# A change to a kernel

A Trainium2 kernel in raw Bass. Each change is traced through the code before it is run; then its result is given, and at the end why.

## The inputs

From the reference program:

~~~python
kernel_name = 'mk_flamingo_gated_d2_seqx_r4_d6b766'
~~~

The reference program's inputs, by name, type and shape:

~~~text
x: float32 [2, 1024, 256]
ctx_1024: float32 [2, 77, 256]
mask_BxS2_bk0: bool [2, 77]
g_xattn: float32 [2]
g_ffn: float32 [2]
L0_xattn_ln_x_g: float32 [256]
L0_xattn_ln_x_b: float32 [256]
L0_xattn_ln_l_g: float32 [256]
L0_xattn_ln_l_b: float32 [256]
L0_xattn_q_gamma: float32 [64]
L0_xattn_k_gamma: float32 [64]
L0_xattn_W_q: float32 [256, 256]
L0_xattn_W_kv: float32 [256, 512]
L0_xattn_W_out: float32 [256, 256]
L0_xattn_b_out: float32 [256]
L0_ffn_W_fc: float32 [1024, 256]
L0_ffn_W_proj: float32 [256, 1024]
L1_xattn_Wq: float32 [256, 1024]
L1_xattn_bq: float32 [1024]
L1_xattn_Wk: float32 [256, 1024]
L1_xattn_bk: float32 [1024]
L1_xattn_Wv: float32 [256, 1024]
L1_xattn_bv: float32 [1024]
L1_xattn_Wo: float32 [1024, 256]
L1_xattn_bo: float32 [256]
L1_xattn_ln_gamma: float32 [256]
L1_xattn_ln_beta: float32 [256]
L1_ffn_Wr: float32 [256, 8]
L1_ffn_br: float32 [8]
L1_ffn_ln_g: float32 [256]
L1_ffn_ln_b: float32 [256]
L1_ffn_W1: float32 [8, 256, 1024]
L1_ffn_b1: float32 [8, 1024]
L1_ffn_W2: float32 [8, 1024, 256]
L1_ffn_b2: float32 [8, 256]
~~~

## The kernel

This version passes the check below. Parts that the changes do not touch are left out, as marked.

~~~python
from contextlib import ExitStack
import numpy as np
import concourse.bass as bass
from concourse import mybir
F32 = mybir.dt.float32
F32R = mybir.dt.float32r
U8 = mybir.dt.uint8
U32 = mybir.dt.uint32
I32 = mybir.dt.int32
ALU = mybir.AluOpType
ACT = mybir.ActivationFunctionType
AX = mybir.AxisListType
ds = bass.ds
P = 128
B, S, D = 2, 1024, 256
KC = D // P
NT = B * S // P
GT = 4
GN = GT * P
NG = NT // GT
BG = NG // B
C = 77
H0, E0 = 4, 64
KEYS = S + C
KPAD = KEYS + 1
KT = S // P + 1
# ... lines 27 to 29 left out
HK = H1 * C
HC = -(-HK // P)
E = 8
ROW = D + 4
# ... lines 34 to 39 stand in the diff
def spike_edges(steps=5, beta=0.9, threshold=1.0):
    f = np.float32
# ... lines 42 to 48 left out
    for n in range(1, steps + 1):
        lo, hi = f(0), f(4)
        while np.nextafter(lo, hi) < hi:
            mid = f((lo + hi) / 2)
            lo, hi = (mid, hi) if spikes(mid) < n else (lo, mid)
# ... lines 54 to 72 left out
    def __init__(self, eng, sem, base=0):
        self.eng, self.sem, self.base, self.n = eng, sem, base, 0
# ... lines 75 to 82 left out
def layers_kernel(nc, t):
    ctx = ExitStack()
    floats = {}
    def sb(where, name, shape, dt=F32):
        floats[id(where)] = floats.get(id(where), 0) + 8 * -(-int(np.prod(shape[1:])) // 8)
        return where.enter_context(nc.sbuf_tensor(name, shape, dt))
    sem = lambda name: ctx.enter_context(nc.semaphore(name))
    PS = ctx.enter_context(nc.psum_tensor("PS", [P, 8, 512], F32))
    PSf = PS[:].rearrange("p k n -> p (k n)")
    XR = sb(ctx, "XR", [P, NT, ROW])
    X = XR[:, :, 0:D]
    ident = sb(ctx, "ident", [P, P])
    ones33 = sb(ctx, "ones33", [33, P], F32R)
# ... lines 96 to 98 left out
    minus_half = sb(ctx, "minus_half", [P, 32])
# ... lines 100 to 112 left out
    fill = sb(ctx, "fill", [P, ROW])
# ... lines 114 to 117 left out
    expert_of = sb(ctx, "expert_of", [P, SLOTS], I32)
    leg = sb(ctx, "leg", [P, KC])
# ... lines 120 to 131 stand in the diff
    lnlg = sb(att, "lnlg", [P, KC])
    lnlb = sb(att, "lnlb", [P, KC])
    lnxg = sb(att, "lnxg", [P, KC])
# ... lines 135 to 157 stand in the diff
    keysT = sb(late, "keysT", [P, FC, B, 2, C])
    vwn = sb(late, "vwn", [C, H1, D])
    Zf = Z[:].rearrange("p s d -> p (s d)")
    ctxT = Zf[:, 0:KC * B * C].rearrange("p (k b c) -> p k b c", k=KC, b=B)
    bqz = Zf[:, KC * B * C:KC * B * C + FC * 33].rearrange("p (c n) -> p c n", c=FC)
# ... lines 163 to 236 left out
    sems = lambda names: [sem(name) for name in names.split()]
    (ctx_in, wts_in, vec_in, l1_in, moe_in, fold_in, vwo_done, vwo_read, ffn_in, vw_in, cross_in, w1_in, w2_in,
# ... lines 239 to 256 stand in the diff
     lif_step, lif_done) = sems(
         "g_bn g_stats rsg_var g_rstd g_z g_zT g_zT_ready h_done relu_ready h_ready y_done lif_step "
         "lif_done")
    (c_bn, c_stats, c_var, c_rstd, c_z, c_zT, c_zT_ready, c_zT_low, c_zb, x_beta, sc_done, c_max, sc_read,
     pexp_ready, c_sum, pnorm_ready, tp_done, tp_act, pvc_done, res_ready, r_bn, r_stats, r_var, r_rstd,
     r_own, x3_ready, x3_copied, x3T_done, x3T_ready, lg_done, lg_ready, x3_stats, x3_meanvar, x3_var,
     x3_once) = sems(
# ... lines 264 to 268 left out
    (e_z, e_zT, e_zT_ready, g1_done, he_act, he_dve, heT_done, heT_act, heT_dve, e_token, e_biased, g2_done,
     oe_ready) = sems(
# ... lines 271 to 275 left out
    out_rows = [sem(f"out_rows{k}") for k in range(2)]
    VECS = 12
# ... lines 278 to 284 stand in the diff
        for g in range(NG):
            dve.wait_ge(x_in[g], 16)
            for i in range(GT * g, GT * g + GT):
                own.add(dve.bn_stats(stats[:, i, :], X[:, i, :]))
# ... lines 289 to 321 left out
        own = Count(pool, pool_own)
# ... lines 323 to 335 left out
    def normalize(dve, b, u):
# ... lines 337 to 339 left out
        for s in range(GT if u < BG else 1):
            row = X[:, b * (S // P) + GT * u + s, :] if u < BG else ctxn[:, b, :]
            at = b * (S // P) + GT * u + s if u < BG else b + NT
# ... lines 343 to 345 left out
    def dve_project(dve, b):
        item = lambda i: b * ITEMS + i
        normalize(dve, b, 0)
        for i in range(ITEMS + 2):
            p = i % 2
            if i < ITEMS:
                dve.wait_ge(sq_ready, item(i) + 1)
                dve.tensor_reduce(ssum[:, p, :], sq[:, p, :].rearrange("p (h e) -> p h e", e=E0), AX.X, ALU.add) \
                   .then_inc(ssum_ready, 1)
# ... lines 355 to 374 stand in the diff
                h = 2 * H0
                rows = PS[:, 2 + i % 3, :].rearrange("p (h e) -> p h e", e=E0)
                dve.tensor_tensor(qk2[:, p, :, :, :], rows.unsqueeze(2).to_broadcast([P, h, 2, E0]),
                                  rrms[:, p, :].unsqueeze(2).unsqueeze(3).to_broadcast([P, h, 2, E0]), ALU.mult) \
                   .then_inc(qk2_ready, 1)
            if i == 0 or i == GT:
                normalize(dve, b, 1 + i // GT)
    def act_project(act, b):
        item = lambda i: b * ITEMS + i
        def scale_rows(u):
            act.wait_ge(zT_done, UNITS * b + u + 1)
            n, g, c = (GN, lnlg, lnlb) if u < BG else (P, lnxg, lnxb)
            for k in range(KC):
                last = act.activation(lnT[:, k, 0:n], PS[:, k, 0:n], ACT.Identity, bias=c[:, k:k + 1],
                                      scale=g[:, k:k + 1])
            last.then_inc(lnT_ready, 1)
        scale_rows(0)
        for i in range(ITEMS + 2):
            p = i % 2
            if i < ITEMS:
# ... lines 395 to 402 stand in the diff
                scale_rows(2)
            if i >= 2:
# ... lines 405 to 421 stand in the diff
                row = X[:, b * (S // P) + GT * g + s, :]
                last = pool.tensor_tensor(row, row, boutb[:], ALU.add)
            last.then_inc(bias_added, 1)
    def pe_project(pe, b):
        item = lambda i: b * ITEMS + i
        def turn_rows(u):
            pe.wait_ge(z_ready, UNITS * b + u + 1)
            if u > 0:
                pe.wait_ge(lnT_ready, UNITS * b + u)
# ... lines 431 to 433 left out
            last.then_inc(zT_done, 1)
        def qkv(i):
            s, p = i % GT, i % 2
            pe.wait_ge(lnT_ready, UNITS * b + i // GT + 1)
            if i >= 3:
                pe.wait_ge(qk2_ready, item(i) - 2)
            for k in range(KC):
                last = pe.matmul(PS[:, 2 + i % 3, :], lnT[:, k, s * P:s * P + P], wqkv[:, k, 0:2 * D],
# ... lines 442 to 448 stand in the diff
            last.then_inc(v_done, 1)
        def turn_heads(i):
            pe.wait_ge(qk2_ready, item(i) + 1)
            if i >= 1:
                pe.wait_ge(low_ready, item(i))
# ... lines 454 to 456 left out
            last.then_inc(qkT_done, 1)
        turn_rows(0)
        for i in range(ITEMS + 2):
            if i < ITEMS:
                qkv(i)
            if i == 3 or i == 7:
# ... lines 463 to 670 stand in the diff
        for k in range(KC):
            for b in range(B):
                last = pe.transpose(PS[:, k0, (k * B + b) * P:(k * B + b) * P + P], ctxn[:, b, k * P:k * P + P], ident[:])
        bank.filled(last)
        for c2 in range(0, FC, 2):
            k0 = bank.to_fill()
            for c in range(2):
                for k in range(KC):
                    at = (c * KC + k) * P
# ... lines 680 to 682 left out
        for w in (wk1, wv1):
            for c in range(FC):
                k0 = bank.to_fill()
# ... lines 686 to 705 left out
        for k in range(KC):
            for c4 in range(0, FC, 4):
                k0 = bank.to_fill()
# ... lines 709 to 711 left out
        for c2 in range(0, FC, 2):
            k0 = bank.to_fill()
            for c in range(2):
                for k in range(KC):
                    at = (c * KC + k) * P
# ... lines 717 to 720 left out
    def act_fold(act):
        vw_bank = Ring(act, vwo_done, vwo_read, VWO_BANKS)
        for b in range(B):
            if b > 0:
                act.wait_ge(vw_out[b - 1], 16)
            for h in range(H1):
                k0 = vw_bank.to_read()
# ... lines 728 to 735 stand in the diff
        bank.read(dve.tensor_copy(ctxT[:].rearrange("p k b c -> p (k b) c"),
                                  PS[:, k0, :].rearrange("p (a n) -> p a n", n=P)[:, :, 0:C]))
        for c2 in range(0, FC, 2):
            k0 = bank.to_read()
            bank.read(dve.tensor_copy(wqT[:, c2:c2 + 2, :], PS[:, k0, :].rearrange("p (c n) -> p c n", c=2)))
# ... lines 741 to 744 left out
        for c in range(FC):
            k0 = bank.to_read()
            for a in range(2):
                lo = slice(a * E0, a * E0 + E0)
# ... lines 749 to 751 left out
        for c in range(FC):
            k0 = bank.to_read()
            bank.read(dve.tensor_scalar(valsT[:, c, :, :], PS[:, k0, 0:B * C].rearrange("p (b c) -> p b c", b=B),
                                        bv1[:, c:c + 1], None, ALU.add))
        for c in range(FC):
# ... lines 757 to 763 left out
            k0 = bank.to_read()
            sums = PS[:, k0, 0:2 * B * C].rearrange("p (b n) -> p b n", b=B)
# ... lines 766 to 769 left out
        for k in range(KC):
            for c4 in range(0, FC, 4):
                k0 = bank.to_read()
                high, low = (w[:, k, c4 * P:c4 * P + 4 * P] for w in (wfcH, wfcL))
                own.add(dve.tensor_copy(high, PS[:, k0, :]))
                own.wait()
                bank.read(dve.tensor_tensor(low, PS[:, k0, :], high.bitcast(F32), ALU.subtract))
        for c2 in range(0, FC, 2):
            k0 = bank.to_read()
            bank.read(dve.tensor_copy(wprojT[:, c2:c2 + 2, :], PS[:, k0, :].rearrange("p (c n) -> p c n", c=2)))
# ... lines 780 to 786 stand in the diff
            sp.wait_ge(vwo_read, H1 * b + H1)
            rows = t["vw_rows"][b]
            sp.dma_start(rows.rearrange("(h c) n -> c h n", c=C), vwn[:]).then_inc(vw_out[b], 16)
# ... lines 790 to 924 left out
        def scores(n, b, p):
            pe.wait_ge(c_zT_low, n + 1)
            if exists(n - 1):
                pe.wait_ge(sc_read, 2 * n)
            for i, (c0, c1) in enumerate(SCORES):
                for z, w in ((zcH, kwH), (zcH, kwL), (zcL, kwH)):
                    for k in range(KC):
                        pe.matmul(PS[:, 1 + i, 0:c1 - c0], z[:, p, k * P:k * P + P], w[:, k, b, c0:c1],
                                  start=w is kwH and z is zcH and k == 0, stop=False)
                last = pe.matmul(PS[:, 1 + i, 0:c1 - c0], ones33[:], kc[:, b, c0:c1], start=False, stop=True)
                if i == 0 or i == len(SCORES) - 1:
                    last.then_inc(sc_done, 1)
        def turn_probs(n, p):
            pe.wait_ge(pnorm_ready, 2 * n + 2)
            for c, (c0, c1) in enumerate(ctx_chunks):
                ins = pe.transpose(PS[0:c1 - c0, 4 + c // 4, c % 4 * P:c % 4 * P + P], pc[:, p, c0:c1], ident[:])
            ins.then_inc(tp_done, 1)
        def values(n, b, p):
            if exists(n - 1):
                pe.wait_ge(res_ready, n)
            pe.wait_ge(tp_act, 4 * n + 4)
            for c, (c0, c1) in enumerate(ctx_chunks):
                r = c1 - c0
                ins = pe.matmul(PS[:, 7, 0:D], pcT[0:r, c, :], vw[0:r, b, c, :], start=c == 0, stop=c == HC - 1)
            ins.then_inc(pvc_done, 1)
# ... lines 950 to 1101 left out
        def numerators(n, p, part):
            h0, h1 = PARTS[part]
            act.wait_ge(sc_read, 2 * n + part + 1)
            pr = pc[:, p, h0 * C:h1 * C]
            act.activation(pr, pr, ACT.Exp).then_inc(pexp_ready, 1)
# ... lines 1107 to 1189 left out
    def pool_consts(pool):
        pool.memset(fill[:], NO_TOKEN).then_inc(const_set, 1)
        pool.memset(upper[:], 1.0).then_inc(const_set, 1)
        pool.memset(onesq[:], 1.0).then_inc(const_set, 1)
        pool.iota(iotas[:, 0, 0:E], pattern=[[1, E]], base=-E, channel_multiplier=0,
                  allow_small_or_imprecise_dtypes=True).then_inc(const_set, 1)
        pool.iota(iotas[:, 1, 0:SLOTS], pattern=[[1, SLOTS]], base=0, channel_multiplier=0,
                  allow_small_or_imprecise_dtypes=True).then_inc(const_set, 1)
        pool.iota(iotas[:, 2, 0:NT], pattern=[[P, NT]], base=0, channel_multiplier=1,
                  allow_small_or_imprecise_dtypes=True).then_inc(const_set, 1)
# ... lines 1200 to 1205 stand in the diff
            pool.dma_start(rows[:, n0:n1, :], fill[:].unsqueeze(1).to_broadcast([P, n1 - n0, ROW]))                 .then_inc(out_rows[p], 16)
    flat = lambda v: v.rearrange("p t e -> p (t e)")
    def pe_route(pe):
        pe.wait_ge(x3T_ready, NT)
        pe.wait_ge(sc_read, 2 * NT)
        pe.wait_ge(const_set, 7)
# ... lines 1212 to 1221 left out
        own = Count(dve, route_own)
# ... lines 1223 to 1281 left out
        tiles, at, step = small(1), 2, 1
# ... lines 1283 to 1485 left out
        for lo in (0, E0):
# ... lines 1487 to 1494 left out
        sp_experts(sp)
    @block.gpsimd
# ... lines 1497 to 1502 stand in the diff
                           pattern=[[-1, P]], channel_multiplier=1).then_inc(ident_set, 1)
        pool_norm(pool)
        pool_consts(pool)
        pool.wait_ge(wts_in, 64)
        pool.wait_ge(tanh_ready, 1)
        pool.tensor_scalar(wout[:], wout[:], tg[:, 0:1], None, ALU.mult).then_inc(wout_scaled, 1)
# ... lines 1509 to 1517 stand in the diff
        pool_cross(pool)
        pool_route(pool)
        pool_experts(pool)
    @block.scalar
    def _(act):
        def column(dst, name, k, done=vec_in):
            act.dma_start(dst, t[name].rearrange("(k p) -> p k", k=k),
                          allow_slow_non_contiguous=True).then_inc(done, 16)
        act.dma_start(gates[:, 0:2], t["g_xattn"].partition_broadcast(P)).then_inc(vec_in, 16)
        act.dma_start(gates[:, 2:4], t["g_ffn"].partition_broadcast(P)).then_inc(vec_in, 16)
        act.dma_start(boutb[:], t["L0_xattn_b_out"].partition_broadcast(P)).then_inc(vec_in, 16)
        column(lnlg[:], "L0_xattn_ln_l_g", KC)
        column(lnlb[:], "L0_xattn_ln_l_b", KC)
        column(lnxg[:], "L0_xattn_ln_x_g", KC)
        column(lnxb[:], "L0_xattn_ln_x_b", KC)
# ... lines 1533 to 1539 stand in the diff
        act.dma_start(b1[:], t["L1_ffn_b1"].rearrange("e (c p) -> p e c", p=P),
                      allow_slow_non_contiguous=True).then_inc(moe_in, 16)
# ... lines 1542 to 1548 stand in the diff
        act_ffn(act)
        act_cross(act)
        act_route(act)
        act_experts(act)
    @block.tensor
# ... lines 1554 to 1562 stand in the diff
        pe_ffn(pe)
        pe_cross(pe)
# ... lines 1565 to 1567 left out
    def _(dve):
# ... lines 1569 to 1577 stand in the diff
        dve.memset(ones33[32:33, :].bitcast(F32), 1.0).then_inc(ones_set, 1)
# ... lines 1579 to 1589 stand in the diff
        dve.wait_ge(tg_ready, 1)
# ... lines 1591 to 1615 left out
~~~

## The check

Each version is built for the chip and then run in the instruction-level simulator with its race detector on. The run must end, and the outputs must be finite and agree with the reference within bounds. A version can fail by a data race, a semaphore race, a deadlock, NaN or inf, wrong values, a read of memory that it has not written, or a refusal by the build. The simulator fills memory that was never written with NaN and refuses most reads of bytes that still belong to an earlier tile. The race detector takes semaphore waits and drains, with what follows from them, as order. Queue order serves between TensorE's matmuls and transposes, except in the row-tile case below; on another engine it does not order a compute instruction's write after an earlier compute instruction's read, whatever the distance. It also counts as data races, when nothing orders them, two engines on one PSUM bank and 32-partition quadrant, reads included; two matmuls from different row tiles of one tiling mode into one bank and quadrant; and two Pool instructions in which different Q7 cores both read or both write the same 16 partitions, the cores being counted from each operand's start partition. A wait on an engine's compute instruction covers its earlier compute instructions. Most reads of SBUF or PSUM bytes last written under another tensor's name are refused, padding included.

## Change 1, to the kernel above

~~~diff
--- before.py
+++ after.py
@@ -34,6 +34,8 @@
 GATE, TOKEN, MEAN, ROOT = D, D + 1, D + 2, D + 3
 SLOTS = (B * S - E) // P + E
 NO_TOKEN = 4096.0
+MASKROW = 64
+SHIFT = 96
 LN_EPS = 1e-5
 RMS_EPS = 1e-8
 MASKED = 1e30
@@ -120,12 +122,15 @@
     leb = sb(ctx, "leb", [P, KC])
     b1 = sb(ctx, "b1", [P, E, FC])
     att = ExitStack()
-    QS = sb(att, "QS", [P, BG, H0, GN], F32R)
-    KH = sb(att, "KH", [P, H0, KPAD], F32R)
-    KL = sb(att, "KL", [P, H0, KPAD], F32R)
-    VHL = sb(att, "VHL", [P, KT, H0, 2, E0], F32R)
-    prob = sb(att, "prob", [P, 2, GT, KEYS])
-    OT = sb(att, "OT", [P, 2, GN])
+    QA = sb(att, "QA", [P, BG, H0, GN], F32R)
+    QB = sb(att, "QB", [P, BG, H0, GN], F32R)
+    KA = sb(att, "KA", [P, H0, KPAD], F32R)
+    KB = sb(att, "KB", [P, H0, KPAD], F32R)
+    V = sb(att, "V", [P, KT, H0, E0])
+    NM = sb(att, "NM", [P, 2, 2, SHIFT + GT], F32R)
+    identr = sb(att, "identr", [P, P], F32R)
+    blocks = sb(att, "blocks", [P, GT, P])
+    onecol = sb(att, "onecol", [P, 1])
     wqkv = sb(att, "wqkv", [P, KC, 3 * D])
     wout = sb(att, "wout", [P, H0, D])
     boutb = sb(att, "boutb", [P, D])
@@ -135,23 +140,23 @@
     lnxb = sb(att, "lnxb", [P, KC])
     qgam = sb(att, "qgam", [P, 1])
     kgam = sb(att, "kgam", [P, 1])
-    masku = sb(att, "masku", [1, B, C], U8)
-    maskr = sb(att, "maskr", [1, B, C + 1], F32R)
+    masku = sb(att, "masku", [P, B, C], U8)
     ssum = sb(att, "ssum", [P, 2, 2 * H0])
     rms2 = sb(att, "rms2", [P, 2, 2 * H0])
     rrms = sb(att, "rrms", [P, 2, 2 * H0])
-    nmax = sb(att, "nmax", [P, 2, GT])
-    lsum = sb(att, "lsum", [P, 2, GT])
-    rl = sb(att, "rl", [P, 2, GT])
+    scratch = sb(att, "scratch", [P, 4])
+    rl = sb(att, "rl", [P, 2, 2, GT])
     proj_buffers = ExitStack()
     lnT = sb(proj_buffers, "lnT", [P, KC, GN])
     sq = sb(proj_buffers, "sq", [P, 2, 2 * D])
     qk2 = sb(proj_buffers, "qk2", [P, 2, 2 * H0, 2, E0])
     proj_buffers.close()
     att_buffers = ExitStack()
-    PB = 4
-    PH = sb(att_buffers, "PH", [P, PB, GN], F32R)
-    PL = sb(att_buffers, "PL", [P, PB, GN], F32R)
+    EB = 4
+    EX = sb(att_buffers, "EX", [P, EB, 2, GN])
+    sumP = sb(att_buffers, "sumP", [P, 2, GN])
+    sumD = sb(att_buffers, "sumD", [P, 2, GN])
+    OT = sb(att_buffers, "OT", [P, 2, GN])
     att_buffers.close()
     att.close()
     late = ExitStack()
@@ -239,18 +244,18 @@
      b2_in, scattered) = sems(
          "ctx_in wts_in vec_in l1_in moe_in fold_in vwo_done vwo_read ffn_in vw_in cross_in w1_in w2_in b2_in "
          "scattered")
-    (ident_set, zero_set, half_set, mask_set, ones_set, const_set, tanh_ready, gam_scaled,
+    (ident_set, zero_set, half_set, ones_set, const_set, tanh_ready, gam_scaled,
      wout_scaled, tg_ready, lnb_scaled, waited_pool, waited_dve, dve_own, route_own) = sems(
-         "ident_set zero_set half_set mask_set ones_set const_set tanh_ready gam_scaled "
+         "ident_set zero_set half_set ones_set const_set tanh_ready gam_scaled "
          "wout_scaled tg_ready lnb_scaled waited_pool waited_dve dve_own route_own")
-    (g_zT_low, fold_own, stats_ready, rstd_ready, pool_own, root_in, root_out, z_ready, zT_done, lnT_ready, qkv_done, v_done, v_high, v_low, sq_ready,
-     ssum_ready, rms_mean, rrms_ready, qk2_ready, qkT_done, high_ready, low_ready, bias_added) = sems(
-         "g_zT_low fold_own stats_ready rstd_ready pool_own root_in root_out z_ready zT_done lnT_ready qkv_done v_done v_high v_low sq_ready "
-         "ssum_ready rms_mean rrms_ready qk2_ready qkT_done high_ready low_ready bias_added")
-    (s_done, max_ready, exp_done, t_done, tile_high, tile_low, pv_done, ot_ready, proj_done, rl_ready,
-     proj_added) = sems(
-         "s_done max_ready exp_done t_done tile_high tile_low pv_done ot_ready proj_done rl_ready "
-         "proj_added")
+    (g_zT_low, fold_own, stats_ready, rstd_ready, pool_own, root_in, root_out, z_ready, zT_done, lnT_ready, qkv_done, v_done, v_ready, sq_ready,
+     ssum_ready, rms_mean, rrms_ready, qk2_ready, qkT_done, high_ready, low_ready, keys_ready, bias_added) = sems(
+         "g_zT_low fold_own stats_ready rstd_ready pool_own root_in root_out z_ready zT_done lnT_ready qkv_done v_done v_ready sq_ready "
+         "ssum_ready rms_mean rrms_ready qk2_ready qkT_done high_ready low_ready keys_ready bias_added")
+    (rows_set, s_done, max_ready, shift_done, shift_ready, st_done, exp_done, pv_done, pool_summed,
+     dve_summed, sum_done, rl_ready, ot_ready, proj_done, proj_added) = sems(
+         "rows_set s_done max_ready shift_done shift_ready st_done exp_done pv_done pool_summed "
+         "dve_summed sum_done rl_ready ot_ready proj_done proj_added")
     (fold_done, fold_read, zeroed, kc_high) = sems(
          "fold_done fold_read zeroed kc_high")
     (g_bn, g_stats, rsg_var, g_rstd, g_z, g_zT, g_zT_ready, h_done, relu_ready, h_ready, y_done,
@@ -278,7 +283,8 @@
     ITEMS = S // P + 1
     UNITS = BG + 1
     LAST = ITEMS - 1
-    MP = BG * H0
+    PAIRS0 = BG * H0 // 2
+    PP = PAIRS0 * B
     key_rows = lambda j: P if j < KT - 1 else C
     def dve_norm(dve):
         own = Count(dve, dve_own)
@@ -355,20 +361,17 @@
                 dve.wait_ge(ssum_ready, item(i) + 1)
                 dve.tensor_scalar(rms2[:, p, :], ssum[:, p, :], 1.0 / E0, RMS_EPS ** 2, ALU.mult, ALU.max) \
                    .then_inc(rms_mean, 1)
-                dve.wait_ge(v_high, item(i) + 1)
-                v = PS[:, 5, 0:D].rearrange("p (h e) -> p h e", h=H0)
-                dve.tensor_tensor(VHL[:, i, :, 1, :], v, VHL[:, i, :, 0, :].bitcast(F32), ALU.subtract).then_inc(v_low, 1)
             if i >= 2:
                 j, s = i - 2, (i - 2) % GT
                 dve.wait_ge(high_ready, item(j) + 1)
                 if j < LAST:
-                    low = QS[E0:P, j // GT, :, s * P:s * P + P]
-                    dve.scalar_tensor_tensor(low, PS[E0:P, 6, :].rearrange("p (h n) -> p h n", h=H0), qgam[E0:P, :],
+                    low = QB[0:E0, j // GT, :, s * P:s * P + P]
+                    dve.scalar_tensor_tensor(low, PS[0:E0, 6, :].rearrange("p (h n) -> p h n", h=H0), qgam[0:E0, :],
                                              low.bitcast(F32), ALU.mult, ALU.subtract)
                 w = P if j < LAST else C + 1
-                cols = slice(j * P, j * P + w)
-                dve.scalar_tensor_tensor(KL[:, :, cols], PS[:, 7, :].rearrange("p (h n) -> p h n", h=H0)[:, :, 0:w],
-                                         kgam[:, :], KH[:, :, cols].bitcast(F32), ALU.mult, ALU.subtract) \
+                low = KB[E0:P, :, j * P:j * P + w]
+                dve.scalar_tensor_tensor(low, PS[E0:P, 7, :].rearrange("p (h n) -> p h n", h=H0)[:, :, 0:w],
+                                         kgam[E0:P, :], low.bitcast(F32), ALU.mult, ALU.subtract) \
                    .then_inc(low_ready, 1)
             if i < ITEMS:
                 dve.wait_ge(rrms_ready, item(i) + 1)
@@ -395,8 +398,8 @@
                 act.wait_ge(qkv_done, item(i) + 1)
                 act.activation(sq[:, p, :], PS[:, 2 + i % 3, :], ACT.Square).then_inc(sq_ready, 1)
                 act.wait_ge(v_done, item(i) + 1)
-                act.activation(VHL[:, i, :, 0, :], PS[:, 5, 0:D].rearrange("p (h e) -> p h e", h=H0), ACT.Copy) \
-                   .then_inc(v_high, 1)
+                act.activation(V[:, i, :, :], PS[:, 5, 0:D].rearrange("p (h e) -> p h e", h=H0), ACT.Copy) \
+                   .then_inc(v_ready, 1)
             if i == 3:
                 scale_rows(1)
             if i == 7:
@@ -405,17 +408,24 @@
                 j, s = i - 2, (i - 2) % GT
                 act.wait_ge(qkT_done, item(j) + 1)
                 if j < LAST:
-                    act.activation(QS[:, j // GT, :, s * P:s * P + P], PS[:, 6, :].rearrange("p (h n) -> p h n", h=H0),
-                                   ACT.Copy, scale=qgam[:, :])
+                    queries = PS[:, 6, :].rearrange("p (h n) -> p h n", h=H0)
+                    act.activation(QB[:, j // GT, :, s * P:s * P + P], queries, ACT.Copy, scale=qgam[:, :])
+                    act.activation(QA[0:E0, j // GT, :, s * P:s * P + P], queries[0:E0], ACT.Copy, scale=qgam[0:E0, :])
                 w = P if j < LAST else C + 1
-                act.activation(KH[:, :, j * P:j * P + w],
+                act.activation(KB[:, :, j * P:j * P + w],
                                PS[:, 7, :].rearrange("p (h n) -> p h n", h=H0)[:, :, 0:w],
                                ACT.Copy, scale=kgam[:, :]).then_inc(high_ready, 1)
     def pool_project(pool, b):
-        for i in range(ITEMS):
+        for i in range(ITEMS + 2):
             p = i % 2
-            pool.wait_ge(rms_mean, b * ITEMS + i + 1)
-            pool.tensor_tensor(rrms[:, p, :], rms2[:, p, :], minus_half[:, 0:2 * H0], ALU.pow).then_inc(rrms_ready, 1)
+            if i < ITEMS:
+                pool.wait_ge(rms_mean, b * ITEMS + i + 1)
+                pool.tensor_tensor(rrms[:, p, :], rms2[:, p, :], minus_half[:, 0:2 * H0], ALU.pow).then_inc(rrms_ready, 1)
+            if i >= 2:
+                j = i - 2
+                w = P if j < LAST else C + 1
+                pool.wait_ge(high_ready, b * ITEMS + j + 1)
+                pool.tensor_copy(KA[0:E0, :, j * P:j * P + w], KB[0:E0, :, j * P:j * P + w].bitcast(F32)).then_inc(keys_ready, 1)
         for g in range(BG):
             wait_apart(pool, z_ready, UNITS * b + g + 1, waited_pool)
             for s in range(GT):
@@ -442,7 +452,7 @@
                                  start=k == 0, stop=k == KC - 1)
             last.then_inc(qkv_done, 1)
             if i >= 1:
-                pe.wait_ge(v_low, item(i))
+                pe.wait_ge(v_ready, item(i))
             for k in range(KC):
                 last = pe.matmul(PS[:, 5, 0:D], lnT[:, k, s * P:s * P + P], wqkv[:, k, 2 * D:3 * D],
                                  start=k == 0, stop=k == KC - 1)
@@ -463,208 +473,215 @@
                 turn_rows(1 + i // GT)
             if i >= 2:
                 turn_heads(i - 2)
-    SCORES_AT = (0, 5 * 512 - KPAD)
-    KEY_CHUNKS = []
-    for at in SCORES_AT:
-        cuts = [at] + [c for c in range(512, 5 * 512, 512) if at < c < at + KPAD] + [at + KPAD]
-        KEY_CHUNKS.append([(c0 // 512, c0 % 512, c0 - at, c1 - at) for c0, c1 in zip(cuts, cuts[1:])])
-    SHARED = 2
-    TURNS = []
-    for m in range(MP):
-        order = [0, 1, 2, "out 0", 3, 4, 5, "out 1", 6, 7, 8]
-        TURNS += [(m, x) if isinstance(x, int) else (m - 1, x) for x in order if isinstance(x, int) or m > 0]
-    TURNS += [(MP - 1, "out 0"), (MP - 1, "out 1")]
-    bank_of = lambda m, x: 5 + TURNS.index((m, x)) % 2
+    CHUNKS = ((0, 512), (512, 1024), (1024, KPAD))
+    MAX_AT, ST_AT, PV_AT, OUT_AT = 0, 3, 5, 6
+    SHIFT_AT, SUM_AT = 128, 384
+    POOL_CHUNKS = 6
+    CHUNK_OF_STEP = {1: (0,), 3: (1, 2), 5: (3, 4), 7: (5, 6), 8: (7, 8)}
+    heads_of = lambda j: (2 * (j % 2), 2 * (j % 2) + 1)
+    pool_read = lambda n, c: (POOL_CHUNKS - 1) * n + max(c, 1)
+    dve_read = lambda n, c: 3 * n + (1 if c < KT - 1 else 2)
     def pe_attend(pe, b):
-        def wait_bank(m, x):
-            at = TURNS.index((m, x))
-            if at >= 2:
-                m0, x0 = TURNS[at - 2]
-                if isinstance(x0, int):
-                    pe.wait_ge(tile_low, KT * (MP * b + m0) + x0 + 1)
-                else:
-                    pe.wait_ge(proj_added, GT * (MP * b + m0) + (2 if x0 == "out 0" else 4))
-        def scores(m, s, shared):
-            g, h, p = m // H0, m % H0, s % 2
-            at = GT * m + s
-            if at >= 2:
-                pe.wait_ge(exp_done, GT * MP * b + at - 1)
-            else:
-                pe.wait_ge(low_ready, ITEMS * b + ITEMS)
-                pe.wait_ge(v_low, ITEMS * b + ITEMS)
-            q = QS[:, g, h, s * P:s * P + P]
-            for bank, c, k0, k1 in KEY_CHUNKS[p]:
-                if (bank == SHARED) == shared:
-                    masked = k1 == KPAD
-                    for k in (KH, KL):
-                        last = pe.matmul(PS[:, bank, c:c + k1 - k0], q, k[:, h, k0:k1], start=k is KH,
-                                         stop=k is KL and not masked)
-                    if masked:
-                        c += S - k0
-                        last = pe.matmul(PS[:, bank, c:c + C + 1], ones33[0:1, :], maskr[0:1, b, :], start=False, stop=True)
-            return last
-        def own_scores(m, s):
-            scores(m, s, False)
-        def shared_scores(m, pair):
-            if GT * m + 2 * pair >= 2:
-                pe.wait_ge(exp_done, GT * MP * b + GT * m + 2 * pair)
-            scores(m, 2 * pair, True)
-            scores(m, 2 * pair + 1, True).then_inc(s_done, 1)
-        def project_out(m, half):
-            n, h, x = MP * b + m, m % H0, f"out {half}"
-            wait_bank(m, x)
+        n0 = PAIRS0 * b
+        def row_scores(j, t, at):
+            n, g, h, s = n0 + j, j // 2, heads_of(j)[t // GT], t % GT
+            for k0, k1 in CHUNKS:
+                last = pe.matmul(PS[:, at + k0 // 512, 0:k1 - k0], QA[0:MASKROW + 1, g, h, s * P:s * P + P],
+                                 KA[0:MASKROW + 1, h, k0:k1], start=True, stop=True)
+            last.then_inc(s_done, 1)
+        def turn_shift(j, i):
+            n = n0 + j
+            pe.wait_ge(max_ready, 2 * GT * n + GT * i + GT)
+            pe.matmul(PS[0:SHIFT + GT, MAX_AT + 2, SHIFT_AT + i * P:SHIFT_AT + i * P + P], NM[:, n % 2, i, :], identr[:],
+                      start=True, stop=True).then_inc(shift_done, 1)
+        def key_scores(j, c):
+            n, g, r = n0 + j, j // 2, key_rows(c)
+            for i, h in enumerate(heads_of(j)):
+                if c == 0:
+                    pe.wait_ge(shift_ready, 2 * n + i + 1)
+                if n > n0 or c > 0:
+                    pe.wait_ge(exp_done, 2 * (KT * n + c) - 1 + i)
+                out, cols = PS[0:r, ST_AT + i, :], slice(c * P, c * P + r)
+                pe.matmul(out, KA[0:SHIFT + GT, h, cols], QA[0:SHIFT + GT, g, h, :], start=True, stop=False)
+                pe.matmul(out, KB[:, h, cols], QB[:, g, h, :], start=False, stop=True).then_inc(st_done, 1)
+        def values(j, c):
+            n, r = n0 + j, key_rows(c)
+            if c == 0 and n > 0:
+                pe.wait_ge(ot_ready, n)
+            pe.wait_ge(exp_done, 2 * (KT * n + c) + 2)
+            for i, h in enumerate(heads_of(j)):
+                last = pe.matmul(PS[i * E0:i * E0 + E0, PV_AT, :], V[0:r, c, h, :], EX[0:r, (KT * n + c) % EB, i, :],
+                                 start=c == 0, stop=c == KT - 1)
+            last.then_inc(pv_done, 1)
+        def sums(j):
+            n = n0 + j
+            pe.wait_ge(dve_summed, 3 * n + 3)
+            if n > 0:
+                pe.wait_ge(rl_ready, n)
+            for i in range(2):
+                for s in range(GT):
+                    last = pe.matmul(PS[:, MAX_AT + 2, SUM_AT + i * GT + s:SUM_AT + i * GT + s + 1],
+                                     sumD[:, i, s * P:s * P + P], onecol[:], start=True, stop=True)
+            last.then_inc(sum_done, 1)
+        def project_out(j, half):
+            n = n0 + j
             if half == 0:
                 pe.wait_ge(ot_ready, n + 1)
-                pe.wait_ge(wout_scaled, 1)
+                if n > 0:
+                    pe.wait_ge(proj_added, 2 * GT * n)
+            else:
+                pe.wait_ge(proj_added, 2 * GT * n + GT)
             for s in (2 * half, 2 * half + 1):
-                last = pe.matmul(PS[:, bank_of(m, x), s % 2 * D:s % 2 * D + D], OT[:, m % 2, s * P:s * P + P],
-                                 wout[:, h, :], start=True, stop=True)
+                for i, h in enumerate(heads_of(j)):
+                    lo = slice(i * E0, i * E0 + E0)
+                    last = pe.matmul(PS[:, OUT_AT + i, s % 2 * D:s % 2 * D + D], OT[lo, n % 2, s * P:s * P + P],
+                                     wout[lo, h, :], start=True, stop=True)
             last.then_inc(proj_done, 1)
-        def turn_probs(m, j):
-            n = MP * b + m
-            wait_bank(m, j)
-            for s in range(GT):
-                if j == 0:
-                    pe.wait_ge(exp_done, GT * n + s + 1)
-                last = pe.transpose(PS[0:key_rows(j), bank_of(m, j), s * P:s * P + P],
-                                    prob[:, m % 2, s, j * P:j * P + key_rows(j)], ident[:])
-            last.then_inc(t_done, 1)
-        def values(m, j):
-            n, h, r = MP * b + m, m % H0, key_rows(j)
-            if j == 0 and m > 0:
-                pe.wait_ge(ot_ready, n)
-            at = (KT * m + j) % PB
-            pe.wait_ge(tile_low, KT * n + j + 1)
-            v = VHL[0:r, j, h, :, :].rearrange("p a e -> p (a e)")
-            pe.matmul(PS[:, 7, :], v, PH[0:r, at, :], start=j == 0, stop=False)
-            pe.matmul(PS[:, 7, :], v, PL[0:r, at, :], start=False, stop=j == KT - 1).then_inc(pv_done, 1)
-        for pair in range(2):
-            own_scores(0, 2 * pair)
-            own_scores(0, 2 * pair + 1)
-            shared_scores(0, pair)
-        for m in range(MP):
-            own = (lambda s: own_scores(m + 1, s)) if m + 1 < MP else (lambda s: None)
-            shared = (lambda pair: shared_scores(m + 1, pair)) if m + 1 < MP else (lambda pair: None)
-            out = (lambda half: project_out(m - 1, half)) if m > 0 else (lambda half: None)
-            own(0)
-            turn_probs(m, 0)
-            turn_probs(m, 1)
-            own(1)
-            shared(0)
-            if m > 0:
-                values(m - 1, 7)
-                values(m - 1, 8)
-            turn_probs(m, 2)
-            values(m, 0)
-            out(0)
-            values(m, 1)
-            turn_probs(m, 3)
-            own(2)
-            turn_probs(m, 4)
-            own(3)
-            shared(1)
-            values(m, 2)
-            turn_probs(m, 5)
-            values(m, 3)
-            out(1)
-            turn_probs(m, 6)
-            values(m, 4)
-            turn_probs(m, 7)
-            values(m, 5)
-            turn_probs(m, 8)
-            values(m, 6)
-        values(MP - 1, KT - 2)
-        values(MP - 1, KT - 1)
-        for half in range(2):
-            project_out(MP - 1, half)
+        pe.wait_ge(high_ready, ITEMS * b + ITEMS)
+        pe.wait_ge(keys_ready, ITEMS * b + ITEMS)
+        pe.wait_ge(rows_set, 8 + b + 1)
+        for t in range(2 * GT):
+            if t >= 2:
+                pe.wait_ge(max_ready, 2 * GT * n0 + t - 1)
+            row_scores(0, t, MAX_AT if t % 2 == 0 else ST_AT)
+        for i in range(2):
+            turn_shift(0, i)
+        pe.wait_ge(low_ready, ITEMS * b + ITEMS)
+        pe.wait_ge(v_ready, ITEMS * b + ITEMS)
+        for j in range(PAIRS0):
+            for c in range(KT):
+                key_scores(j, c)
+                if j + 1 < PAIRS0:
+                    if c < 2 * GT:
+                        pe.wait_ge(max_ready, 2 * GT * (n0 + j + 1) + c)
+                        row_scores(j + 1, c, MAX_AT)
+                    if c == 5:
+                        turn_shift(j + 1, 0)
+                    if c == KT - 1:
+                        turn_shift(j + 1, 1)
+                if j > 0:
+                    if c == 2:
+                        sums(j - 1)
+                        project_out(j - 1, 0)
+                    if c == 4:
+                        project_out(j - 1, 1)
+                for done in CHUNK_OF_STEP.get(c, ()):
+                    values(j, done)
+        sums(PAIRS0 - 1)
+        project_out(PAIRS0 - 1, 0)
+        project_out(PAIRS0 - 1, 1)
     def dve_attend(dve, b):
-        def row_max(m, s):
-            at = SCORES_AT[s % 2]
-            dve.wait_ge(s_done, 2 * (MP * b + m) + s // 2 + 1)
-            dve.tensor_reduce(nmax[:, m % 2, s:s + 1], PSf[:, at:at + KEYS], AX.X, ALU.max, negate=True) \
-               .then_inc(max_ready, 1)
-        def low_part(m, j):
-            n, r, at = MP * b + m, key_rows(j), (KT * m + j) % PB
-            dve.wait_ge(tile_high, KT * n + j + 1)
-            dve.tensor_tensor(PL[0:r, at, :], PS[0:r, bank_of(m, j), :], PH[0:r, at, :].bitcast(F32), ALU.subtract) \
-               .then_inc(tile_low, 1)
-        def reciprocals(m):
-            dve.wait_ge(exp_done, GT * (MP * b + m) + GT)
-            dve.reciprocal(rl[:, m % 2, :], lsum[:, m % 2, :]).then_inc(rl_ready, 1)
-        def add_out(m, half):
-            n, g = MP * b + m, m // H0
+        n0 = PAIRS0 * b
+        def row_max(j, t, at):
+            n = n0 + j
+            dve.wait_ge(s_done, 2 * GT * n + t + 1)
+            dve.tensor_reduce(NM[:, n % 2, t // GT, SHIFT + t % GT:SHIFT + t % GT + 1], PSf[:, 512 * at:512 * at + KEYS],
+                              AX.X, ALU.max, negate=True).then_inc(max_ready, 1)
+        def keep_shift(j, i):
+            n, g, h = n0 + j, j // 2, heads_of(j)[i]
+            dve.wait_ge(shift_done, 2 * n + i + 1)
+            turned = PS[SHIFT:SHIFT + GT, MAX_AT + 2, SHIFT_AT + i * P:SHIFT_AT + i * P + P]
+            dve.tensor_tensor(QA[SHIFT:SHIFT + GT, g, h, :].rearrange("p (s n) -> p s n", s=GT),
+                              turned.unsqueeze(1).to_broadcast([GT, GT, P]), blocks[SHIFT:SHIFT + GT, :, :],
+                              ALU.mult).then_inc(shift_ready, 1)
+        def sum_first(j):
+            n = n0 + j
+            dve.wait_ge(exp_done, 2 * (KT * n + KT - 2) + 2)
+            if n > 0:
+                dve.wait_ge(sum_done, n)
+            at = [(KT * n + c) % EB for c in (POOL_CHUNKS, POOL_CHUNKS + 1)]
+            dve.tensor_tensor(sumD[:], EX[:, at[0], :, :], EX[:, at[1], :, :], ALU.add).then_inc(dve_summed, 1)
+        def sum_rest(j):
+            n = n0 + j
+            dve.wait_ge(exp_done, 2 * (KT * n + KT - 1) + 2)
+            dve.wait_ge(dve_summed, 3 * n + 1)
+            dve.tensor_tensor(sumD[0:C], sumD[0:C], EX[0:C, (KT * n + KT - 1) % EB, :, :], ALU.add).then_inc(dve_summed, 1)
+            dve.wait_ge(pool_summed, pool_read(n, POOL_CHUNKS - 1))
+            dve.wait_ge(dve_summed, 3 * n + 2)
+            dve.tensor_tensor(sumD[:], sumD[:], sumP[:], ALU.add).then_inc(dve_summed, 1)
+        def reciprocals(j):
+            n = n0 + j
+            dve.wait_ge(sum_done, n + 1)
+            dve.reciprocal(rl[:, n % 2].rearrange("p i s -> p (i s)"),
+                           PS[:, MAX_AT + 2, SUM_AT:SUM_AT + 2 * GT]).then_inc(rl_ready, 1)
+        def add_out(j, half):
+            n, g = n0 + j, j // 2
             dve.wait_ge(proj_done, 2 * n + half + 1)
             if half == 0:
                 dve.wait_ge(rl_ready, n + 1)
-            for s in (2 * half, 2 * half + 1):
-                if m % H0 == 0:
-                    dve.wait_ge(bias_added, BG * b + g + 1)
+                dve.wait_ge(bias_added, BG * b + g + 1)
+            for i in range(2):
+                for s in (2 * half, 2 * half + 1):
+                    done = 2 * GT * n + GT * half + 2 * i + s % 2
+                    if done >= 2:
+                        dve.wait_ge(proj_added, done - 1)
+                    row = X[:, b * (S // P) + GT * g + s, :]
+                    dve.scalar_tensor_tensor(row, PS[:, OUT_AT + i, s % 2 * D:s % 2 * D + D], rl[:, n % 2, i, s:s + 1],
+                                             row, ALU.mult, ALU.add).then_inc(proj_added, 1)
+        for t in range(2 * GT):
+            row_max(0, t, MAX_AT if t % 2 == 0 else ST_AT)
+            if t == GT:
+                keep_shift(0, 0)
+        keep_shift(0, 1)
+        for j in range(PAIRS0):
+            for c in range(KT):
+                if j + 1 < PAIRS0 and c < 2 * GT:
+                    row_max(j + 1, c, MAX_AT)
+                if j + 1 < PAIRS0 and c == 5:
+                    keep_shift(j + 1, 0)
+                if j > 0 and c == 2:
+                    reciprocals(j - 1)
+                    add_out(j - 1, 0)
+                if j > 0 and c == 4:
+                    add_out(j - 1, 1)
+                if c == KT - 2:
+                    sum_first(j)
+                if j + 1 < PAIRS0 and c == KT - 1:
+                    keep_shift(j + 1, 1)
+            sum_rest(j)
+        reciprocals(PAIRS0 - 1)
+        add_out(PAIRS0 - 1, 0)
+        add_out(PAIRS0 - 1, 1)
+    def pool_attend(pool, b):
+        for j in range(PAIRS0):
+            n = PAIRS0 * b + j
+            if n > 0:
+                pool.wait_ge(dve_summed, 3 * n)
+            for c in range(1, POOL_CHUNKS):
+                pool.wait_ge(exp_done, 2 * (KT * n + c) + 2)
+                before = EX[:, KT * n % EB, :, :] if c == 1 else sumP[:]
+                if c > 1:
+                    pool.wait_ge(pool_summed, pool_read(n, c - 1))
+                pool.tensor_tensor(sumP[:], before, EX[:, (KT * n + c) % EB, :, :], ALU.add).then_inc(pool_summed, 1)
+    def act_attend(act, b):
+        n0 = PAIRS0 * b
+        def numerators(j, c):
+            n, r = n0 + j, key_rows(c)
+            k = KT * n + c
+            if k >= EB:
+                m, d = divmod(k - EB, KT)
+                act.wait_ge(pv_done, k - EB + 1)
+                if d < POOL_CHUNKS:
+                    act.wait_ge(pool_summed, pool_read(m, d))
                 else:
-                    dve.wait_ge(proj_added, GT * n - GT + s + 1)
-                row = X[:, b * (S // P) + GT * g + s, :]
-                dve.scalar_tensor_tensor(row, PS[:, bank_of(m, f"out {half}"), s % 2 * D:s % 2 * D + D],
-                                         rl[:, m % 2, s:s + 1], row, ALU.mult, ALU.add).then_inc(proj_added, 1)
-        for s in range(GT):
-            row_max(0, s)
-        for m in range(MP):
-            nxt = (lambda s: row_max(m + 1, s)) if m + 1 < MP else (lambda s: None)
-            out = (lambda half: add_out(m - 1, half)) if m > 0 else (lambda half: None)
-            low_part(m, 0)
-            low_part(m, 1)
-            nxt(0)
-            nxt(1)
-            low_part(m, 2)
-            out(0)
-            low_part(m, 3)
-            low_part(m, 4)
-            nxt(2)
-            nxt(3)
-            low_part(m, 5)
-            out(1)
-            low_part(m, 6)
-            reciprocals(m)
-            low_part(m, 7)
-            low_part(m, 8)
-        for half in range(2):
-            add_out(MP - 1, half)
-    def act_attend(act, b):
-        def exps(m, s):
-            at = SCORES_AT[s % 2]
-            act.wait_ge(max_ready, GT * (MP * b + m) + s - s % 2 + 2)
-            act.activation(prob[:, m % 2, s, :], PSf[:, at:at + KEYS], ACT.Exp,
-                           bias=nmax[:, m % 2, s:s + 1], accum_out=lsum[:, m % 2, s:s + 1]).then_inc(exp_done, 1)
-        def high_part(m, j):
-            n, r, at = MP * b + m, key_rows(j), (KT * m + j) % PB
-            act.wait_ge(t_done, KT * n + j + 1)
-            act.wait_ge(pv_done, KT * n + j + 1)
-            act.activation(PH[0:r, at, :], PS[0:r, bank_of(m, j), :], ACT.Copy).then_inc(tile_high, 1)
-        def copy_out(m):
-            act.wait_ge(pv_done, KT * (MP * b + m) + KT + PB)
-            act.activation(OT[:, m % 2, :], PS[:, 7, :], ACT.Copy).then_inc(ot_ready, 1)
-        for s in range(GT):
-            exps(0, s)
-        for m in range(MP):
-            nxt = (lambda s: exps(m + 1, s)) if m + 1 < MP else (lambda s: None)
-            high_part(m, 0)
-            high_part(m, 1)
-            if m > 0:
-                copy_out(m - 1)
-            high_part(m, 2)
-            nxt(0)
-            nxt(1)
-            high_part(m, 3)
-            high_part(m, 4)
-            high_part(m, 5)
-            nxt(2)
-            high_part(m, 6)
-            nxt(3)
-            high_part(m, 7)
-            high_part(m, 8)
-        copy_out(MP - 1)
+                    act.wait_ge(dve_summed, dve_read(m, d))
+            for i in range(2):
+                act.wait_ge(st_done, 2 * k + i + 1)
+                act.activation(EX[0:r, k % EB, i, :], PS[0:r, ST_AT + i, :], ACT.Exp).then_inc(exp_done, 1)
+        def copy_out(j):
+            n = n0 + j
+            act.wait_ge(pv_done, KT * n + KT)
+            act.activation(OT[:, n % 2, :], PS[:, PV_AT, :], ACT.Copy).then_inc(ot_ready, 1)
+        for j in range(PAIRS0):
+            for c in range(KT):
+                numerators(j, c)
+                if j > 0 and c == 0:
+                    copy_out(j - 1)
+        copy_out(PAIRS0 - 1)
     ctx_chunks = [(c0, min(c0 + P, HK)) for c0 in range(0, HK, P)]
     def pe_fold(pe):
         bank, vw_bank = Ring(pe, fold_done, fold_read, FOLD_BANKS), Ring(pe, vwo_done, vwo_read, VWO_BANKS)
-        pe.wait_ge(proj_added, GT * MP * B)
+        pe.wait_ge(proj_added, 2 * GT * PP)
         pe.wait_ge(ctx_in, 16)
         pe.wait_ge(fold_in, 16 * 4)
         k0 = bank.to_fill()
@@ -728,8 +745,7 @@
                 vw_bank.read(act.activation(vwn[:, h, :], PS[0:C, k0, 0:D], ACT.Copy))
     def dve_fold(dve):
         bank, own = Ring(dve, fold_done, fold_read, FOLD_BANKS), Count(dve, fold_own)
-        dve.wait_ge(proj_added, GT * MP * B)
-        dve.wait_ge(pv_done, KT * MP * B + PB)
+        dve.wait_ge(proj_added, 2 * GT * PP)
         dve.wait_ge(l1_in, 48)
         dve.memset(bqz[:], 0.0).then_inc(zeroed, 1)
         k0 = bank.to_read()
@@ -780,7 +796,7 @@
     FOLD_BANKS, VWO_BANKS = [0, 1, 2, 3, 4], [5, 6, 7]
     FOLD_ALL = 1 + FC // 2 + 2 * FC + 3 * FC + FC
     def sp_fold(sp):
-        sp.wait_ge(proj_added, GT * MP * B)
+        sp.wait_ge(proj_added, 2 * GT * PP)
         sp.dma_start(wfc, t["L0_ffn_W_fc"].rearrange("(c p) d -> p c d", p=P)).then_inc(ffn_in, 16)
         sp.dma_start(wproj, t["L0_ffn_W_proj"].rearrange("(k p) f -> p k f", p=P)).then_inc(ffn_in, 16)
         for b in range(B):
@@ -1200,6 +1216,11 @@
         pool.wait_ge(const_set, 6)
         pool.affine_select(out=upper[:], in_=upper[:], compare_op=ALU.is_gt, fill=0.0, base=0,
                            pattern=[[1, P]], channel_multiplier=-1).then_inc(const_set, 1)
+    def pool_rows(pool):
+        pool.wait_ge(rows_set, 4)
+        pool.affine_select(out=blocks[:], in_=blocks[:], compare_op=ALU.not_equal, fill=1.0, base=-SHIFT,
+                           pattern=[[-1, GT], [0, P]], channel_multiplier=1).then_inc(rows_set, 1)
+        pool.tensor_copy(identr[:], ident[:]).then_inc(rows_set, 1)
     def pool_fill(pool):
         rows = t["sorted"].rearrange("(n p) r -> p n r", p=P)
         for p, (n0, n1) in enumerate(((0, SLOTS // 2), (SLOTS // 2, SLOTS))):
@@ -1497,6 +1518,11 @@
     def _(pool):
         pool.memset(ctxn[:], 0.0).then_inc(zero_set, 1)
         pool.memset(ident[:], 0.0).then_inc(ident_set, 1)
+        pool.memset(QA[:].bitcast(F32), 0.0).then_inc(rows_set, 1)
+        pool.memset(KA[:].bitcast(F32), 0.0).then_inc(rows_set, 1)
+        pool.memset(NM[:].bitcast(F32), 0.0).then_inc(rows_set, 1)
+        pool.memset(blocks[:], 0.0).then_inc(rows_set, 1)
+        pool.memset(onecol[:], 1.0)
         pool.memset(minus_half[:], -0.5).then_inc(half_set, 1)
         pool.wait_ge(ident_set, 1)
         pool.affine_select(out=ident[:], in_=ident[:], compare_op=ALU.not_equal, fill=1.0, base=0,
@@ -1509,9 +1535,11 @@
         pool.tensor_scalar(boutb[:], boutb[:], tg[:, 0:1], None, ALU.mult).then_inc(wout_scaled, 1)
         pool.tensor_scalar(tg5[:], tg[:, 2:3], 0.2, None, ALU.mult).then_inc(tg_ready, 1)
         pool.wait_ge(wout_scaled, 2)
-        with pool.Fori(0, B) as b:
+        pool_rows(pool)
+        for b in range(B):
             pool_project(pool, b)
-        pool.wait_ge(proj_added, GT * MP * B)
+            pool_attend(pool, b)
+        pool.wait_ge(proj_added, 2 * GT * PP)
         pool.memset(keysT[:].rearrange("p c b a n -> p (c b a n)"), 0.0).then_inc(zeroed, 1)
         pool_fill(pool)
         pool_ffn(pool)
@@ -1533,7 +1561,7 @@
         for lo in (0, E0):
             column(qgam[lo:lo + E0, :], "L0_xattn_q_gamma", 1)
             column(kgam[lo:lo + E0, :], "L0_xattn_k_gamma", 1)
-        act.dma_start(masku[:], t["mask_BxS2_bk0"].rearrange("(a b) c -> a b c", a=1)).then_inc(vec_in, 16)
+        act.dma_start(masku[MASKROW:MASKROW + 1], t["mask_BxS2_bk0"].rearrange("(a b) c -> a b c", a=1)).then_inc(vec_in, 16)
         for done, dst, name, k in ((l1_in, bq1[:], "L1_xattn_bq", FC), (l1_in, bk1[:], "L1_xattn_bk", FC), (l1_in, bv1[:], "L1_xattn_bv", FC),
                                    (moe_in, leg[:], "L1_ffn_ln_g", KC), (moe_in, leb[:], "L1_ffn_ln_b", KC)):
             column(dst, name, k, done)
@@ -1542,7 +1570,7 @@
         act.wait_ge(vec_in, 16 * VECS)
         act.activation(tg[:], gates[:], ACT.Tanh).then_inc(tanh_ready, 1)
         act.wait_ge(gam_scaled, 1)
-        with act.Fori(0, B) as b:
+        for b in range(B):
             act_project(act, b)
             act_attend(act, b)
         act_fold(act)
@@ -1554,9 +1582,8 @@
     def _(pe):
         pe.wait_ge(ident_set, 2)
         pe.wait_ge(wts_in, 64)
-        pe.wait_ge(mask_set, 2)
         pe.wait_ge(ones_set, 3)
-        with pe.Fori(0, B) as b:
+        for b in range(B):
             pe_project(pe, b)
             pe_attend(pe, b)
         pe_fold(pe)
@@ -1569,9 +1596,9 @@
         dve_norm(dve)
         dve.wait_ge(vec_in, 16 * VECS)
         dve.tensor_scalar(qgam[:], qgam[:], E0 ** -0.5, None, ALU.mult).then_inc(gam_scaled, 1)
-        dve.memset(maskr[:].bitcast(F32), 0.0).then_inc(mask_set, 1)
-        dve.wait_ge(mask_set, 1)
-        dve.tensor_scalar(maskr[:, :, 0:C], masku[:], 1.0, MASKED, ALU.subtract, ALU.mult).then_inc(mask_set, 1)
+        dve.wait_ge(rows_set, 4)
+        dve.memset(QA[MASKROW:MASKROW + 1].bitcast(F32), 1.0).then_inc(rows_set, 1)
+        dve.memset(KA[SHIFT:SHIFT + GT].bitcast(F32), 1.0).then_inc(rows_set, 1)
         dve.memset(ones33[:].bitcast(F32), 0.0).then_inc(ones_set, 1)
         dve.wait_ge(ones_set, 1)
         dve.memset(ones33[0:1, :].bitcast(F32), 1.0).then_inc(ones_set, 1)
@@ -1579,11 +1606,13 @@
         dve.memset(rsg[:, 0:1], 0.0).then_inc(lif_done, 2)
         dve.memset(rsg[:, 1:2], 0.0).then_inc(y_done, 1)
         dve.memset(rsg[:, 2:3], 0.0).then_inc(oe_ready, 4)
-        dve.memset(nmax[:, 0, 0:1], 0.0).then_inc(pv_done, PB)
-        dve.memset(nmax[:, 0, 1:2], 0.0).then_inc(lg_ready, 1)
-        dve.memset(nmax[:, 0, 2:3], 0.0).then_inc(x3_stats, 1)
-        dve.memset(nmax[:, 0, 3:4], 0.0).then_inc(x3_var, 4)
-        with dve.Fori(0, B) as b:
+        dve.memset(scratch[:, 1:2], 0.0).then_inc(lg_ready, 1)
+        dve.memset(scratch[:, 2:3], 0.0).then_inc(x3_stats, 1)
+        dve.memset(scratch[:, 3:4], 0.0).then_inc(x3_var, 4)
+        for b in range(B):
+            dve.tensor_scalar(KA[MASKROW:MASKROW + 1, :, S:S + C],
+                              masku[MASKROW:MASKROW + 1, b, :].unsqueeze(1).to_broadcast([1, H0, C]), 1.0, MASKED,
+                              ALU.subtract, ALU.mult).then_inc(rows_set, 1)
             dve_project(dve, b)
             dve_attend(dve, b)
         dve_fold(dve)
~~~

### Trace

1. The hunks in order.
- Constants MASKROW=64 and SHIFT=96.
- SBUF: QS/KH/KL/VHL/prob give way to QA, QB, KA, KB, V, NM, identr, blocks, onecol. masku is widened to P partitions. maskr, nmax and lsum go; scratch comes; rl is reshaped. PH/PL become EX, sumP, sumD, OT.
- Semaphores: mask_set, v_high, v_low and the tile and transpose ones go. rows_set, keys_ready, shift_done, shift_ready, st_done and the sum ones come.
- Projection on DVE, Act, Pool and PE: low and high parts, key copy, v_ready.
- Attention on PE, DVE, Pool and Act is rewritten: banks 0-2 for row scores, 3-4 for transposed scores, 5 for values, 6-7 for output.
- Fold waits on proj_added become 2·GT·PP.
- pool_rows, the initial memsets and the mask DMA to partition 64 are new. Fori becomes a Python loop on every engine.

2. Space. The old fixed large buffers are 4096+2·4408+4608+8808+1024 = 27352 floats, plus an overlay of 4096. The new ones are 8192+8816+2304+400+128+512 = 20352, plus an overlay of 4096+1024·3 = 7168. The sum shrinks by several thousand floats.

3. rows_set. Pool memsets of QA, KA, NM and blocks give 4. `pool_rows` and DVE both wait for 4 before adding. DVE adds 2 (QA row 64, KA rows 96-99), Pool adds 2 (blocks, identr), and the DVE mask row adds 1, giving 9. PE waits `8 + b + 1` = 9 for b=0. Only all nine increments can meet it, since the tenth comes after DVE's attend of b=0. onecol has no increment of its own, but the later Pool increments cover it.

4. Operands of the row scores. QA[0:65] needs rows 0-63 from Act (high_ready) and row 64 from DVE. KA[0:65] needs rows 0-63 from Pool (keys_ready) and row 64 from the mask write. PE waits `high_ready` 9, `keys_ready` 9 and `rows_set` 9. Column 1101 of KA's row 64 keeps the memset zero. Every byte is written first.

5. Projection. Act writes QB and KB over all partitions; `high_ready` sits on the last of three activations. DVE overwrites QB[0:64] and KB[64:128] after high_ready. Pool reads KB[0:64], which DVE leaves alone. The PSUM halves and the gamma operand start on the same partitions (0 or 64). PE refills banks 6 and 7 only after low_ready, in turn_heads. For Pool there is no wait on low_ready, and none is needed, as the partitions are disjoint. The product is high·low plus low·high, as the split wants.

6. Start of attend on PE, b=0, n0=0. Banks 2-4 held projection rows, and their readers signalled sq_ready and qk2_ready. Bank 5 was read by Act before its last high_ready. Thus t=0 into banks 0-2 and t=1 into banks 3-5 are ordered.

7. Do the first eight row tiles run to the end? PE: `if t >= 2: pe.wait_ge(max_ready, 2 * GT * n0 + t - 1)`.
- t=2 waits for 1, t=3 for 2, t=4 for 3, t=5 for 4, t=6 for 5, t=7 for 6.
- Only after the loop come `turn_shift(0, 0)` and `turn_shift(0, 1)`, which increment shift_done.

DVE: `for t in range(2 * GT): row_max(0, t, ...)` and `if t == GT: keep_shift(0, 0)`.
- row_max 0, 1, 2, 3, 4 raise max_ready to 5.
- At t=4 keep_shift(0,0) runs `dve.wait_ge(shift_done, 2 * n + i + 1)` = 1.

PE at that moment: t=5 passed with 4 and t=6 passes with 5. t=7 needs 6, which is row_max(0,5), queued on DVE behind keep_shift(0,0). shift_done can rise only in turn_shift, queued on PE behind t=7.

8. Can anything else break that cycle? max_ready is incremented only in row_max and shift_done only in turn_shift. The start-up pre-increments on DVE go to lif_done, y_done, oe_ready, lg_ready, x3_stats and x3_var, not to these two. shift_done is a new name, so no left-out unchanged line can carry it; max_ready's users lie in the rewritten attend code. No branch skips keep_shift. DVE runs its stream in order, and so does PE's sequencer with its waits. So the cycle closes on every schedule: PE waits for the sixth maximum, and DVE waits for the first turned shift. Act is waiting on st_done and Pool on exp_done, so neither helps.

9. Bank 2 beyond that point. In the main loop at c=5 PE issues `row_scores(j + 1, 5, MAX_AT)` and then `turn_shift(j + 1, 0)`, whose wait is max_ready 8n+4, already passed. DVE's row_max(j+1, 5) reads bank 2 columns 0-76 while PE writes columns 128-255 of the same bank and quadrants. The Trainium skill's PSUM page says guarding is by bank and quadrant, not by address. This would be a bank conflict, and the prologue's row_max(0,6) against turn_shift(0,0) would be another. Both lie after the stuck point: turn_shift is never issued.

10. Is any race met before the stop? Executed row scores alternate banks 0-2 and 3-5. t=2 waits for maximum 0, t=3 for maximum 1, and so on, so each bank is rewritten only after its reader. NM columns 96-99 of distinct t are disjoint, and the Pool memset of NM is covered by DVE's own wait of 4 on rows_set. pool_project's bias additions follow z_ready and touch X before the first add_out. Nothing unordered turns up in the printed lines.

11. Build rules. `tensor_reduce` into an F32R column is a maximum, not a sum; whether the builder objects to that the printed lines do not show. The affine_select on blocks uses a 2-D pattern of [GT, P], matching the tile. Matmul outputs start at partition 0 or 64, and the DVE operands at 96 start on a quadrant.

12. Weighing. The prologue cycle between `keep_shift(0, 0)` at t=4 and row_scores at t=7 is certain and comes first. The bank 2 overlap is real in the code but unreachable in a run. The forecast is a hang in the first attend of batch 0, with PE on max_ready 6 (value 5) and DVE on shift_done 1 (value 0).

Verdict before the run: it deadlocks (chance of passing: 3 in 100).

### Result

The version failed with a data race.

~~~text
RaceCondition: Single-core race (core 0)
WRITE(sq) without proper synchronization with prior op READ(sq) which is DVE instruction #60, but this WRITE is only synchronized with DVE instructions through #59.
Prior Instruction I-6037 : DVE TensorReduce wait:S[sq_ready]>=1 out=[dt.float32@ssum_set:[[16, 128], [1, 8]]] in=[dt.float32@sq_set:[[1024, 128], [64, 8], [1, 64]]] op=AluOpType.add axis=AxisListType.X  update:S[ssum_ready]++1
Current Instruction I-1013 : ACT Activation wait:S[qkv_done]>=3 out=[dt.float32@sq_set:[[1024, 128], [1, 512]]] in=[dt.float32@PS_set+2048:[[4096, 128], [1, 512]], 0, 1, 0] func=ActivationFunctionType.Square  update:S[sq_ready]++1
~~~

## Trying a fix

Act instruction I-1013, the Square of item 2 (`qkv_done` >= 3), rewrites `sq` slot 0. DVE #60, I-6037, is item 0's `tensor_reduce` of that slot; the write is ordered only through DVE #59. Before, DVE reduced item 0 and then raised `v_low`, and PE waited for it in front of item 1's value matmul. Now `pe.wait_ge(v_ready, item(i))` hears Act alone. Item 3 against item 1 is equally open: `qk2_ready` >= 1 covers only item 0. Act must wait for the reduce two items back, and `ssum_ready` counts exactly that. Step 7's cycle and step 9's bank 2 overlaps lie behind this fault and are mended too. Bank 2 also lacks waits for `keep_shift` before row tile 6, for `row_max` before `sums`, and for `reciprocals` before row tile 3.

~~~diff
--- before.py
+++ after.py
@@ -397,4 +397,6 @@
             if i < ITEMS:
                 act.wait_ge(qkv_done, item(i) + 1)
+                if i >= 2:
+                    act.wait_ge(ssum_ready, item(i) - 1)
                 act.activation(sq[:, p, :], PS[:, 2 + i % 3, :], ACT.Square).then_inc(sq_ready, 1)
                 act.wait_ge(v_done, item(i) + 1)
@@ -492,5 +494,7 @@
         def turn_shift(j, i):
             n = n0 + j
-            pe.wait_ge(max_ready, 2 * GT * n + GT * i + GT)
+            pe.wait_ge(max_ready, 2 * GT * n + 2 * i + 6)
+            if i == 1:
+                pe.wait_ge(shift_ready, 2 * n + 1)
             pe.matmul(PS[0:SHIFT + GT, MAX_AT + 2, SHIFT_AT + i * P:SHIFT_AT + i * P + P], NM[:, n % 2, i, :], identr[:],
                       start=True, stop=True).then_inc(shift_done, 1)
@@ -517,4 +521,6 @@
             n = n0 + j
             pe.wait_ge(dve_summed, 3 * n + 3)
+            if j + 2 < PAIRS0:
+                pe.wait_ge(max_ready, 2 * GT * (n + 2) + 3)
             if n > 0:
                 pe.wait_ge(rl_ready, n)
@@ -545,4 +551,5 @@
                 pe.wait_ge(max_ready, 2 * GT * n0 + t - 1)
             row_scores(0, t, MAX_AT if t % 2 == 0 else ST_AT)
+        pe.wait_ge(max_ready, 2 * GT * n0 + 2 * GT)
         for i in range(2):
             turn_shift(0, i)
@@ -555,4 +562,8 @@
                     if c < 2 * GT:
                         pe.wait_ge(max_ready, 2 * GT * (n0 + j + 1) + c)
+                        if c == 3 and j > 0:
+                            pe.wait_ge(rl_ready, n0 + j)
+                        if c == 6:
+                            pe.wait_ge(shift_ready, 2 * (n0 + j + 1) + 1)
                         row_scores(j + 1, c, MAX_AT)
                     if c == 5:
@@ -621,6 +632,5 @@
         for t in range(2 * GT):
             row_max(0, t, MAX_AT if t % 2 == 0 else ST_AT)
-            if t == GT:
-                keep_shift(0, 0)
+        keep_shift(0, 0)
         keep_shift(0, 1)
         for j in range(PAIRS0):
~~~

Act's wait is for a reduce whose Square is already issued, so it closes the `sq` race without a cycle. The prologue now takes all eight maxima before either shift. Each added bank 2 wait asks for a DVE step that stands before DVE's next wait on PE, so the two streams should advance in turn. No space changes. The remaining risk is a fault in the attention rewrite or in left-out lines such as `normalize`, which this early stop hid. Chance of passing: 66 in 100.

The patched version passed the check.

The run confirms that the patched version passes, though not on a chip. The `ssum_ready` wait cures the reuse of `sq`; from item 4 on it asks for order already there. The bank 2 waits and the moved `keep_shift(0, 0)` rest on recounting, as no run tested those hunks alone. The prologue gives up the overlap of the first shift with its last maxima, and `turn_shift(0, 1)` now waits for `keep_shift(0, 0)`. The change otherwise stands.

## Why change 1 failed

The deciding rule is the check's: a wait on an engine's compute instruction covers its earlier compute instructions. In the passing kernel PE's `pe.wait_ge(v_low, item(i))` in `qkv(1)` therefore covered DVE's reduce as well, and `qkv(2)` came behind it. A chip is exposed too: the Trainium skill's overview says engines are independent and unsynchronised access to the same memory is a real hazard. How often timing would expose it was not run.

From item 4 on, Act has already waited for a `qkT_done` that PE raised only after a `low_ready` that DVE raised behind the needed reduce, so in each batch items 2 and 3 alone were open.

The trace in hindsight. No step visited `sq`. Step 5 checked the projection's QB, KB and PSUM banks, and step 10 said "Nothing unordered turns up in the printed lines" after looking only at row scores, NM and X. Step 1 recorded that the v_low and v_high semaphores go, but what else `v_low` ordered was never asked. The replacement of `pe.wait_ge(v_low, item(i))` by `v_ready`, beside `p = i % 2` and a Square waiting only on `qkv_done`, showed the loss.

The cycle in steps 7 and 8 recounts correctly: PE at t=7 needs `max_ready` 6 while DVE stops after five maxima. It lies behind the projection, so step 12's "comes first" is false, and the deadlock itself was not run. Step 9's conflict in bank 2 was not run either. The patched version has neither: `keep_shift(0, 0)` follows all eight maxima, and the shifts and sums stay in bank 2 with a wait between each PE write and the DVE read before it.

To carry over. When a change drops a wait or puts another engine's increment in its place, list every access that was ordered through the old wait, whatever the tile, and recount each reuse until another wait covers it, here items 2 and 3 of `sq`.
